# Per-expert row capacity of the routed feed-forward, and the split of tokens between the fixed expert blocks and the overflow blocks

A Trainium2 kernel in Tile, reviewed for correctness before it was run.

## The reference

~~~python
import numpy as np
import jax
import jax.numpy as jnp
def _softmax(x, axis=-1):
    return jax.nn.softmax(x, axis=axis)
def _gelu(x):
    return jax.nn.gelu(x, approximate=True)
def _silu(x):
    return jax.nn.silu(x)
def _sigmoid(x):
    return jax.nn.sigmoid(x)
def _layernorm(x, axis=-1, eps=1e-05):
    m = jnp.mean(x, axis=axis, keepdims=True)
    v = jnp.var(x, axis=axis, keepdims=True)
    return (x - m) / jnp.sqrt(v + eps)
def _scatter_add(tgt, idx, src, axis=0):
    return tgt.at[idx].add(src)
def _segment_sum(src, seg, n):
    return jax.ops.segment_sum(src, seg, n)
kernel_name = 'mk_seq_preln_d1_jaxref_r8_71c02e'
def setup_inputs(seed: int=0):
    np.random.seed(seed)
    _w = jnp.asarray
    def _L0_attn_setup():
        import jax, jax.numpy as jnp
        import numpy as np
        N_HEADS = 16
        N_KV_HEADS = 4
        MAX_TIMESCALE = 10000.0
        def rms_norm(x):
            var = jnp.mean(jnp.square(x.astype(jnp.float32)), axis=-1, keepdims=True)
            return (x * jax.lax.rsqrt(var + 1e-06)).astype(x.dtype)
        def rotate_half(x):
            x1, x2 = jnp.split(x, 2, axis=-1)
            return jnp.concatenate([-x2, x1], axis=-1)
        def sine_table(features, length):
            fraction = jnp.arange(0, features, 2, dtype=jnp.float32) / features
            inv_freq = 1.0 / MAX_TIMESCALE ** fraction
            sinusoid = jnp.arange(length, dtype=jnp.float32)[:, None] * inv_freq[None, :]
            sinusoid = jnp.concatenate([sinusoid, sinusoid], axis=-1)
            return (jnp.sin(sinusoid), jnp.cos(sinusoid))
        key = jax.random.key(seed)
        ks = jax.random.split(key, 5)
        B, T, C = (2, 128, 256)
        N, K = (N_HEADS, N_KV_HEADS)
        H = C // N
        init_std = np.sqrt(2.0 / (5.0 * C))
        wang_std = 2.0 / 24 / np.sqrt(N * H)
        x = jax.random.normal(ks[0], (B, T, C), dtype=jnp.float32)
        q_kernel = jax.random.normal(ks[1], (C, N * H), dtype=jnp.float32) * init_std
        k_kernel = jax.random.normal(ks[2], (C, K * H), dtype=jnp.float32) * init_std
        v_kernel = jax.random.normal(ks[3], (C, K * H), dtype=jnp.float32) * init_std
        out_kernel = jax.random.normal(ks[4], (N * H, C), dtype=jnp.float32) * wang_std
        return {'x': x, 'q_kernel': q_kernel, 'k_kernel': k_kernel, 'v_kernel': v_kernel, 'out_kernel': out_kernel}
    _L0_attn_in = _L0_attn_setup()
    def _L0_ffn_setup():
        import jax, jax.numpy as jnp
        import numpy as np
        TOP_K = 4
        key = jax.random.key(seed)
        ks = jax.random.split(key, 8)
        B, S, H = (1, 128, 256)
        E, I = (60, 176)
        I_SH = 704
        s = 0.02
        return {'hidden_states': jax.random.normal(ks[0], (B, S, H), jnp.float32), 'gate_w': jax.random.normal(ks[1], (E, H), jnp.float32) * s, 'shared_gate_w': jax.random.normal(ks[2], (1, H), jnp.float32) * s, 'w13': jax.random.normal(ks[3], (E, 2 * I, H), jnp.float32) * s, 'w2': jax.random.normal(ks[4], (E, H, I), jnp.float32) * s, 'se_gate_up_w': jax.random.normal(ks[5], (2 * I_SH, H), jnp.float32) * s, 'se_down_w': jax.random.normal(ks[6], (H, I_SH), jnp.float32) * s}
    _L0_ffn_in = _L0_ffn_setup()
    _d = {'L0_attn_x': _L0_attn_in['x'], 'L0_attn_q_kernel': _L0_attn_in['q_kernel'], 'L0_attn_k_kernel': _L0_attn_in['k_kernel'], 'L0_attn_v_kernel': _L0_attn_in['v_kernel'], 'L0_attn_out_kernel': _L0_attn_in['out_kernel'], 'L0_ffn_gate_w': _L0_ffn_in['gate_w'], 'L0_ffn_shared_gate_w': _L0_ffn_in['shared_gate_w'], 'L0_ffn_w13': _L0_ffn_in['w13'], 'L0_ffn_w2': _L0_ffn_in['w2'], 'L0_ffn_se_gate_up_w': _L0_ffn_in['se_gate_up_w'], 'L0_ffn_se_down_w': _L0_ffn_in['se_down_w']}
    _x0 = _d['L0_attn_x']
    _d['L0_attn_x'] = jax.random.normal(jax.random.fold_in(jax.random.key(seed), 1), (2, 1024, 256), dtype=_x0.dtype)
    del _x0
    return _d
def reference(L0_attn_x, L0_attn_q_kernel, L0_attn_k_kernel, L0_attn_v_kernel, L0_attn_out_kernel, L0_ffn_gate_w, L0_ffn_shared_gate_w, L0_ffn_w13, L0_ffn_w2, L0_ffn_se_gate_up_w, L0_ffn_se_down_w):
    def _L0_attn_ref(x, q_kernel, k_kernel, v_kernel, out_kernel):
        import jax, jax.numpy as jnp
        import numpy as np
        N_HEADS = 16
        N_KV_HEADS = 4
        MAX_TIMESCALE = 10000.0
        def rms_norm(x):
            var = jnp.mean(jnp.square(x.astype(jnp.float32)), axis=-1, keepdims=True)
            return (x * jax.lax.rsqrt(var + 1e-06)).astype(x.dtype)
        def rotate_half(x):
            x1, x2 = jnp.split(x, 2, axis=-1)
            return jnp.concatenate([-x2, x1], axis=-1)
        def sine_table(features, length):
            fraction = jnp.arange(0, features, 2, dtype=jnp.float32) / features
            inv_freq = 1.0 / MAX_TIMESCALE ** fraction
            sinusoid = jnp.arange(length, dtype=jnp.float32)[:, None] * inv_freq[None, :]
            sinusoid = jnp.concatenate([sinusoid, sinusoid], axis=-1)
            return (jnp.sin(sinusoid), jnp.cos(sinusoid))
        B, T, C = x.shape
        N, K = (N_HEADS, N_KV_HEADS)
        G = N // K
        H = C // N
        q = rms_norm(jnp.dot(x, q_kernel))
        k = rms_norm(jnp.dot(x, k_kernel))
        v = jnp.dot(x, v_kernel)
        q = q.reshape(B, T, K, G, H)
        k = k.reshape(B, T, K, H)
        v = v.reshape(B, T, K, H)
        sin, cos = sine_table(H, T)
        qcos = cos[None, :, None, None, :]
        qsin = sin[None, :, None, None, :]
        kcos = cos[None, :, None, :]
        ksin = sin[None, :, None, :]
        q = (q * qcos + rotate_half(q) * qsin).astype(x.dtype)
        k = (k * kcos + rotate_half(k) * ksin).astype(x.dtype)
        scale = jax.lax.rsqrt(jnp.array(H, dtype=jnp.float32)).astype(q.dtype)
        logits = jnp.einsum('btkgh,bskh->bkgts', q * scale, k)
        probs = jax.nn.softmax(logits.astype(jnp.float32), axis=-1).astype(logits.dtype)
        encoded = jnp.einsum('bkgts,bskh->btkgh', probs, v)
        encoded = encoded.reshape(B, T, N * H)
        return jnp.dot(encoded, out_kernel)
    def _L0_ffn_ref(hidden_states, gate_w, shared_gate_w, w13, w2, se_gate_up_w, se_down_w):
        import jax, jax.numpy as jnp
        import numpy as np
        TOP_K = 4
        orig_shape = hidden_states.shape
        E, H = gate_w.shape
        I = w2.shape[2]
        x = hidden_states.reshape(-1, H)
        M = x.shape[0]
        gu = x @ se_gate_up_w.T
        I_sh = se_down_w.shape[1]
        shared = jax.nn.silu(gu[:, :I_sh]) * gu[:, I_sh:] @ se_down_w.T
        shared = shared * jax.nn.sigmoid(x @ shared_gate_w.T)
        logits = x @ gate_w.T
        probs = jax.nn.softmax(logits.astype(jnp.float32), axis=-1)
        weights, sel = jax.lax.top_k(probs, TOP_K)
        cw = jnp.zeros((M, E), jnp.float32).at[jnp.arange(M)[:, None], sel].add(weights)
        def step(acc, ews):
            w13_e, w2_e, cw_e = ews
            gu_e = x @ w13_e.T
            h = jax.nn.silu(gu_e[:, :I]) * gu_e[:, I:]
            return (acc + cw_e[:, None] * (h @ w2_e.T), None)
        sparse, _ = jax.lax.scan(step, jnp.zeros((M, H), jnp.float32), (w13, w2, cw.T))
        return (shared + sparse).reshape(orig_shape)
    x = L0_attn_x
    x = x + _L0_attn_ref(_layernorm(x, axis=-1), L0_attn_q_kernel, L0_attn_k_kernel, L0_attn_v_kernel, L0_attn_out_kernel)
    x = x + _L0_ffn_ref(_layernorm(x, axis=-1), L0_ffn_gate_w, L0_ffn_shared_gate_w, L0_ffn_w13, L0_ffn_w2, L0_ffn_se_gate_up_w, L0_ffn_se_down_w)
    return x
_drawn_inputs = setup_inputs
def setup_inputs(seed=0):
    import zlib
    import numpy as np
    out = dict(_drawn_inputs(seed))
    spreads = {}
    factors = {'L0_attn_q_kernel': 8.0,
     'L0_attn_k_kernel': 8.0,
     'L0_attn_v_kernel': 8.0,
     'L0_attn_out_kernel': 8.0,
     'L0_ffn_gate_w': 8.0,
     'L0_ffn_shared_gate_w': 8.0,
     'L0_ffn_w13': 8.0,
     'L0_ffn_w2': 8.0,
     'L0_ffn_se_gate_up_w': 3.997,
     'L0_ffn_se_down_w': 4.004}
    for name, (base, spread) in spreads.items():
        noise = np.random.default_rng([zlib.crc32(name.encode()), seed]).standard_normal(out[name].shape)
        drawn = base * np.exp(spread * noise) if base else spread * noise
        out[name] = jnp.asarray(drawn.astype(out[name].dtype))
    for name, factor in factors.items():
        out[name] = (out[name] * factor).astype(out[name].dtype)
    return out
~~~

## The kernel before

This version passed the check below.

~~~python
from contextlib import ExitStack, contextmanager
import concourse.bass as bass
import concourse.tile as tile
from concourse import mybir
from concourse.masks import make_identity
from concourse._compat import with_exitstack
F32 = mybir.dt.float32
BF16 = mybir.dt.bfloat16
I32 = mybir.dt.int32
AF = mybir.ActivationFunctionType
ALU = mybir.AluOpType
AX = mybir.AxisListType
PSUM = bass.MemoryType.PSUM
P = 128
B, T, C = 2, 1024, 256
NT = B * T // P
TPB = T // P
NH, NKV, H = 16, 4, 16
G = NH // NKV
CC = C // P
QB = 512
E, I = 60, 176
ISH = 704
NC2 = -(-ISH // P)
TOPK = 4
IB = I - P
W1C = 2 * P + 64 + IB
LN_EPS = 1e-5
RMS_EPS = 1e-6
FB = 512
RB = 4
CAP = 208
SP = CAP // 2
OB = -(-(NT * P - CAP) // P)
EC = E * CAP
@with_exitstack
def attention_moe_kernel(
    ctx: ExitStack,
    tc: tile.TileContext,
    x: bass.AP,
    wqkv: bass.AP,
    wout: bass.AP,
    wgate: bass.AP,
    wexp: bass.AP,
    ws1: bass.AP,
    ws2: bass.AP,
    rope: bass.AP,
    sel: bass.AP,
    tri: bass.AP,
    out: bass.AP,
):
    nc = tc.nc
    xt = x.flatten_outer_dims().rearrange("(n p) c -> p n c", p=P)
    ot = out.flatten_outer_dims().rearrange("(n p) c -> p n c", p=P)
    const = ctx.enter_context(tc.tile_pool(name="const", bufs=1))
    small = ctx.enter_context(tc.tile_pool(name="small", bufs=4))
    acc = const.tile([P, NT, C], F32, name="acc")
    ident = const.tile([P, P], F32, name="ident")
    make_identity(nc, ident)
    ln_eps = const.tile([P, 1], F32, name="ln_eps")
    nc.vector.memset(ln_eps, LN_EPS)
    rms_eps = const.tile([P, 1], F32, name="rms_eps")
    nc.vector.memset(rms_eps, RMS_EPS)
    wgate_sb = const.tile([P, CC, E + 1], F32, name="wgate_sb")
    wpool = ctx.enter_context(tc.tile_pool(name="wpool", bufs=4))
    tri_sb = const.tile([P, P], F32, name="tri_sb")
    dram = ctx.enter_context(tc.tile_pool(name="dram", bufs=1, space=bass.MemoryType.DRAM))
    xg = dram.tile([EC + E * OB * P, C], F32, name="xg")
    yg = dram.tile([EC, C], F32, name="yg")
    yo = dram.tile([E * OB * P, C], F32, name="yo")
    def row_stats(src, mv, i):
        st = small.tile([P, nc.vector.BN_STATS_DIM], F32, tag="st", name=f"st{i}")
        nc.vector.bn_stats(st, src)
        nc.vector.bn_aggr(mv, st)
    def rstd_of(dst, var, eps, scale, n):
        sd = small.tile([P, n], F32, tag="sd", name="sd")
        nc.scalar.activation(sd, var, AF.Sqrt, bias=eps, scale=scale)
        nc.vector.reciprocal(dst, sd)
    with tc.tile_pool(name="aconst", bufs=1) as ac, tc.tile_pool(
        name="awork", bufs=2
    ) as aw, tc.tile_pool(name="probs", bufs=4) as pp, tc.tile_pool(
        name="ps_misc", bufs=2, space=PSUM
    ) as ps_misc, tc.tile_pool(name="ps_sc", bufs=2, space=PSUM) as ps_sc, tc.tile_pool(
        name="ps_av", bufs=2, space=PSUM
    ) as ps_av:
        for c in range(4):
            n = NT // 4
            nc.sync.dma_start(acc[:, c * n : (c + 1) * n, :], xt[:, c * n : (c + 1) * n, :])
        wqkv_sb = ac.tile([P, CC, NH * H + 2 * NKV * H], F32, name="wqkv_sb")
        nc.scalar.dma_start(wqkv_sb, wqkv.rearrange("(c p) n -> p c n", p=P))
        rope_sb = ac.tile([P, TPB, 2 * H], F32, name="rope_sb")
        nc.scalar.dma_start(rope_sb, rope)
        sel_sb = ac.tile([P, P], F32, name="sel_sb")
        nc.scalar.dma_start(sel_sb, sel)
        nc.scalar.dma_start(wgate_sb, wgate.rearrange("(c p) n -> p c n", p=P))
        nc.scalar.dma_start(tri_sb, tri)
        void = ac.tile([SP, 2, C], F32, name="void")
        nc.gpsimd.memset(void, 0.0)
        for e in range(E):
            rows = xg[e * CAP : (e + 1) * CAP, :].rearrange("(t p) c -> p t c", p=SP)
            nc.sync.dma_start(rows, void)
        wout_sb = ac.tile([P, NKV, C], F32, name="wout_sb")
        nc.gpsimd.memset(wout_sb, 0.0)
        wout_j = wout.rearrange("(g j h) c -> j h g c", g=NKV, j=G)
        for j in range(G):
            nc.scalar.dma_start(wout_sb[32 * j : 32 * j + H, :, :], wout_j[j])
        qpad = [ac.tile([P, NH, 32], F32, name=f"qpad{i}") for i in range(2)]
        kpad = [ac.tile([P, NKV, G, 32], F32, name=f"kpad{i}") for i in range(2)]
        for t in (*qpad, *kpad):
            nc.gpsimd.memset(t, 0.0)
        vaug = ac.tile([P, NT, NKV, 32], F32, name="vaug")
        nc.gpsimd.memset(vaug, 1.0)
        mv = ac.tile([P, NT, 2], F32, name="mv")
        rstd = ac.tile([P, NT], F32, name="rstd")
        ss = ac.tile([P, NT, 2], F32, name="ss")
        rqk = ac.tile([P, NT, 2], F32, name="rqk")
        qk = ac.tile([P, NT, (NH + NKV) * H], F32, name="qk")
        qT = ac.tile([P, NKV, NT * P], F32, name="qT")
        kT = ac.tile([P, NKV, NT * P], F32, name="kT")
        def project(b):
            tiles = range(b * TPB, (b + 1) * TPB)
            of_b = slice(b * TPB, (b + 1) * TPB)
            for i in tiles:
                row_stats(acc[:, i, :], mv[:, i, :], i)
            rstd_of(rstd[:, of_b], mv[:, of_b, 1], ln_eps, 1.0, TPB)
            for i in tiles:
                xn = aw.tile([P, C], F32, tag="xn", name=f"xn{i}")
                nc.vector.tensor_scalar(
                    xn, acc[:, i, :], mv[:, i, 0:1], rstd[:, i : i + 1], ALU.subtract, ALU.mult
                )
                tp = ps_misc.tile([P, CC, P], F32, tag="misc", name=f"xtp{i}")
                for c in range(CC):
                    nc.tensor.transpose(tp[:, c, :], xn[:, c * P : (c + 1) * P], ident)
                xnT = aw.tile([P, CC, P], F32, tag="xnT", name=f"xnT{i}")
                nc.scalar.copy(xnT, tp)
                pq = ps_misc.tile([P, 384], F32, tag="misc", name=f"pq{i}")
                for c in range(CC):
                    nc.tensor.matmul(
                        pq, lhsT=xnT[:, c, :], rhs=wqkv_sb[:, c, :], start=c == 0, stop=c == CC - 1
                    )
                nc.vector.tensor_copy(qk[:, i, :], pq[:, 0:320])
                nc.vector.tensor_copy(
                    vaug[:, i, :, 0:H], pq[:, 320:384].rearrange("p (k h) -> p k h", k=NKV)
                )
                sq = aw.tile([P, 320], F32, tag="sq", name=f"sq{i}")
                nc.scalar.activation(
                    sq[:, 0:256], qk[:, i, 0:256], AF.Square, accum_out=ss[:, i, 0:1]
                )
                nc.scalar.activation(
                    sq[:, 256:320], qk[:, i, 256:320], AF.Square, accum_out=ss[:, i, 1:2]
                )
            for s, n in ((0, NH * H), (1, NKV * H)):
                rstd_of(rqk[:, of_b, s], ss[:, of_b, s], rms_eps, 1.0 / n, TPB)
            for i in tiles:
                qn = aw.tile([P, NH + NKV, H], F32, tag="qn", name=f"qn{i}")
                qnf = qn.rearrange("p n h -> p (n h)")
                nc.vector.tensor_scalar_mul(qnf[:, 0:256], qk[:, i, 0:256], rqk[:, i, 0:1])
                nc.vector.tensor_scalar_mul(qnf[:, 256:320], qk[:, i, 256:320], rqk[:, i, 1:2])
                cs = rope_sb[:, i % TPB, :]
                n = NH + NKV
                hh = H // 2
                t1 = aw.tile([P, n, H], F32, tag="t1", name=f"t1_{i}")
                nc.vector.tensor_tensor(
                    t1, qn, cs[:, None, 0:H].to_broadcast([P, n, H]), ALU.mult
                )
                t2 = aw.tile([P, n, H], F32, tag="t2", name=f"t2_{i}")
                nc.gpsimd.tensor_tensor(
                    t2[:, :, 0:hh],
                    qn[:, :, hh:H],
                    cs[:, None, H : H + hh].to_broadcast([P, n, hh]),
                    ALU.mult,
                )
                nc.gpsimd.tensor_tensor(
                    t2[:, :, hh:H],
                    qn[:, :, 0:hh],
                    cs[:, None, H + hh : 2 * H].to_broadcast([P, n, hh]),
                    ALU.mult,
                )
                qp, kp = qpad[i % 2], kpad[i % 2]
                nc.vector.tensor_add(qp[:, :, 0:H], t1[:, 0:NH, :], t2[:, 0:NH, :])
                nc.vector.tensor_add(
                    kp[:, :, :, 0:H],
                    t1[:, NH:n, None, :].to_broadcast([P, NKV, G, H]),
                    t2[:, NH:n, None, :].to_broadcast([P, NKV, G, H]),
                )
                for src, dst, copy in (
                    (qp.rearrange("p (g j) h -> p g (j h)", g=NKV), qT, nc.scalar.copy),
                    (kp.rearrange("p g j h -> p g (j h)"), kT, nc.vector.tensor_copy),
                ):
                    tp = ps_misc.tile([P, NKV, P], F32, tag="misc", name=f"qtp{i}")
                    for g in range(NKV):
                        nc.tensor.transpose(tp[:, g, :], src[:, g, :], ident)
                    copy(dst[:, :, i * P : (i + 1) * P], tp)
        def attend(b):
            for qb in range(T // QB):
                t0 = b * T + qb * QB
                encT = aw.tile([P, NKV, QB], F32, tag="encT", name=f"encT{b}_{qb}")
                for g in range(NKV):
                    av = ps_av.tile([P, QB], F32, tag="av", name=f"av{b}_{qb}_{g}")
                    def scores(s):
                        s0 = (b * TPB + s) * P
                        es = []
                        for half in range(2):
                            sc = ps_sc.tile([P, 2, QB], F32, tag="sc", name="sc")
                            for jj in range(2):
                                r = 32 * (2 * half + jj)
                                nc.tensor.matmul(
                                    sc[:, jj, :],
                                    lhsT=kT[r : r + H, g, s0 : s0 + P],
                                    rhs=qT[r : r + H, g, t0 : t0 + QB],
                                    start=True,
                                    stop=True,
                                )
                            ex = pp.tile([P, 2, QB], F32, tag="ex", name="ex")
                            nc.scalar.activation(ex, sc, AF.Exp, scale=1.0 / H**0.5)
                            es.append(ex)
                        return es
                    def values(s, es):
                        for j in range(G):
                            nc.tensor.matmul(
                                av[32 * j : 32 * j + 32, :],
                                lhsT=vaug[:, b * TPB + s, g, :],
                                rhs=es[j // 2][:, j % 2, :],
                                start=s == 0,
                                stop=s == TPB - 1,
                            )
                    ahead = scores(0)
                    for s in range(TPB):
                        es = ahead
                        if s + 1 < TPB:
                            ahead = scores(s + 1)
                        values(s, es)
                    raw = aw.tile([P, QB], F32, tag="raw", name="raw")
                    nc.vector.tensor_copy(raw, av)
                    den = ps_misc.tile([P, QB], F32, tag="misc", name="den")
                    nc.tensor.matmul(den, lhsT=sel_sb, rhs=raw, start=True, stop=True)
                    rec = aw.tile([P, QB], F32, tag="rec", name="rec")
                    nc.vector.reciprocal(rec, den)
                    nc.vector.tensor_mul(encT[:, g, :], raw, rec)
                for t in range(QB // P):
                    i = t0 // P + t
                    po = ps_misc.tile([P, C], F32, tag="misc", name=f"po{i}")
                    for g in range(NKV):
                        nc.tensor.matmul(
                            po,
                            lhsT=encT[:, g, t * P : (t + 1) * P],
                            rhs=wout_sb[:, g, :],
                            start=g == 0,
                            stop=g == NKV - 1,
                        )
                    nc.vector.tensor_add(acc[:, i, :], po, acc[:, i, :])
        for b in range(B):
            project(b)
        for b in range(B):
            attend(b)
    fconst = ctx.enter_context(tc.tile_pool(name="fconst", bufs=1))
    x2T = fconst.tile([P, CC, NT * P], F32, name="x2T")
    ws1_sb = fconst.tile([P, CC, 2 * ISH], F32, name="ws1_sb")
    nc.sync.dma_start(ws1_sb, ws1.rearrange("(c p) n -> p c n", p=P))
    ws2_sb = fconst.tile([P, NC2, C], F32, name="ws2_sb")
    nc.sync.dma_start(ws2_sb, ws2.rearrange("(c p) n -> p c n", p=P))
    xs = fconst.tile([P, NT, C], F32, name="xs")
    wk = fconst.tile([P, NT, TOPK], F32, name="wk")
    sg = fconst.tile([P, NT], F32, name="sg")
    at = fconst.tile([P, NT, 8], F32, name="at")
    idx = fconst.tile([P, NT, TOPK], I32, name="idx")
    idr = fconst.tile([P, NT, TOPK], I32, name="idr")
    wkr = fconst.tile([P, NT, TOPK], F32, name="wkr")
    cnt = fconst.tile([P, E], F32, name="cnt")
    nblk = fconst.tile([1, E + 1], I32, name="nblk")
    base = fconst.tile([P, E], F32, name="base")
    base2 = fconst.tile([P, E], F32, name="base2")
    rowno = fconst.tile([P, OB], F32, name="rowno")
    scatters = []
    with tc.tile_pool(name="rconst", bufs=1) as rc, tc.tile_pool(
        name="rwork", bufs=3
    ) as rw, tc.tile_pool(name="ps_r", bufs=2, space=PSUM) as ps_r:
        nc.gpsimd.iota(
            base, [[CAP, E]], base=1, channel_multiplier=0, allow_small_or_imprecise_dtypes=True
        )
        nc.gpsimd.iota(
            base2,
            [[OB * P - CAP, E]],
            base=EC - CAP,
            channel_multiplier=0,
            allow_small_or_imprecise_dtypes=True,
        )
        nc.gpsimd.iota(
            rowno,
            [[P, OB]],
            base=CAP,
            channel_multiplier=1,
            allow_small_or_imprecise_dtypes=True,
        )
        tri_b = rc.tile([P, P], BF16, name="tri_b")
        nc.vector.tensor_copy(tri_b, tri_sb)
        ones_b = rc.tile([P, P], BF16, name="ones_b")
        nc.gpsimd.memset(ones_b, 1.0)
        pad = rc.tile([P, 4, 8 - TOPK], F32, name="pad")
        for f in range(8 - TOPK):
            nc.gpsimd.memset(pad[:, :, f : f + 1], -1.0 - f)
        took = rc.tile([P, NT, E], BF16, name="took")
        before = rc.tile([P, NT + 1, E], BF16, name="before")
        nc.gpsimd.memset(before[:, 0, :], 0.0)
        mv2 = rc.tile([P, NT, 2], F32, name="mv2")
        rstd2 = rc.tile([P, NT], F32, name="rstd2")
        for i in range(NT):
            row_stats(acc[:, i, :], mv2[:, i, :], i)
        rstd_of(rstd2, mv2[:, :, 1], ln_eps, 1.0, NT)
        for n in range(NT // RB):
            tiles = range(n * RB, (n + 1) * RB)
            lg = ps_r.tile([P, RB, 64], F32, tag="lg", name=f"lg{n}")
            for t, i in enumerate(tiles):
                xn = xs[:, i, :]
                nc.vector.tensor_scalar(
                    xn,
                    acc[:, i, :],
                    mv2[:, i, 0:1],
                    rstd2[:, i : i + 1],
                    ALU.subtract,
                    ALU.mult,
                )
                tp = ps_r.tile([P, CC, P], F32, tag="tp2", name=f"tp2_{i}")
                for c in range(CC):
                    nc.tensor.transpose(tp[:, c, :], xn[:, c * P : (c + 1) * P], ident)
                cols = slice(i * P, (i + 1) * P)
                nc.scalar.copy(x2T[:, :, cols], tp)
                for c in range(CC):
                    nc.tensor.matmul(
                        lg[:, t, 0 : E + 1],
                        lhsT=x2T[:, c, cols],
                        rhs=wgate_sb[:, c, :],
                        start=c == 0,
                        stop=c == CC - 1,
                    )
            of_n = slice(n * RB, (n + 1) * RB)
            nc.vector.tensor_copy(sg[:, of_n], lg[:, :, E])
            nmx = small.tile([P, RB], F32, tag="nmx", name=f"nmx{n}")
            nc.vector.tensor_reduce(nmx, lg[:, :, 0:E], AX.X, ALU.max)
            ex = rw.tile([P, RB, E], F32, tag="rex", name=f"rex{n}")
            nc.vector.tensor_tensor(
                ex, lg[:, :, 0:E], nmx[:, :, None].to_broadcast([P, RB, E]), ALU.subtract
            )
            nc.scalar.activation(ex, ex, AF.Exp)
            sm = small.tile([P, RB], F32, tag="sm", name=f"sm{n}")
            nc.vector.tensor_reduce(sm, ex, AX.X, ALU.add)
            nc.vector.reciprocal(sm, sm)
            pr = rw.tile([P, RB, E + 4], F32, tag="pr", name=f"pr{n}")
            nc.vector.tensor_mul(
                pr[:, :, 0:E], ex, sm[:, :, None].to_broadcast([P, RB, E])
            )
            nc.gpsimd.tensor_copy(pr[:, :, E : E + 4], pad)
            top = rw.tile([P, RB, 8], F32, tag="top", name=f"top{n}")
            for t in range(RB):
                nc.vector.max(top[:, t, :], pr[:, t, 0:E])
            nc.vector.tensor_copy(top[:, :, TOPK:8], pad)
            rest = rw.tile([P, RB, E + 4], F32, tag="rest", name=f"rest{n}")
            for t in range(RB):
                nc.vector.match_replace(rest[:, t, :], top[:, t, :], pr[:, t, :], 0.0)
            cw = rw.tile([P, RB, E], F32, tag="cw", name=f"cw{n}")
            nc.vector.tensor_sub(cw, pr[:, :, 0:E], rest[:, :, 0:E])
            mk = rw.tile([P, RB, E], F32, tag="mk", name=f"mk{n}")
            nc.vector.tensor_single_scalar(mk, cw, 0.0, ALU.is_gt)
            nc.gpsimd.tensor_copy(took[:, of_n, :], mk)
            pos = ps_r.tile([P, RB, 64], F32, tag="pos", name=f"pos{n}")
            for t, i in enumerate(tiles):
                nc.gpsimd.tensor_add(before[:, i + 1, :], before[:, i, :], took[:, i, :])
                nc.tensor.matmul(
                    pos[:, t, 0:E], lhsT=tri_b, rhs=took[:, i, :], start=True, stop=False
                )
                nc.tensor.matmul(
                    pos[:, t, 0:E], lhsT=ones_b, rhs=before[:, i, :], start=False, stop=True
                )
            slot = rw.tile([P, RB, E], F32, tag="slot", name=f"slot{n}")
            nc.vector.tensor_tensor(
                slot, pos[:, :, 0:E], base[:, None, :].to_broadcast([P, RB, E]), ALU.add
            )
            more = rw.tile([P, RB, E], F32, tag="more", name=f"more{n}")
            nc.vector.scalar_tensor_tensor(
                more,
                pos[:, :, 0:E],
                CAP - 0.5,
                base2[:, None, :].to_broadcast([P, RB, E]),
                ALU.is_gt,
                ALU.mult,
            )
            nc.vector.tensor_add(slot, slot, more)
            nc.vector.tensor_mul(slot, slot, mk)
            hit = rw.tile([P, E], F32, tag="hit", name=f"hit{n}")
            for t, i in enumerate(tiles):
                nc.vector.max(at[:, i, :], slot[:, t, :])
                for k in range(TOPK):
                    nc.vector.scalar_tensor_tensor(
                        hit,
                        slot[:, t, :],
                        at[:, i, k : k + 1],
                        cw[:, t, :],
                        ALU.is_equal,
                        ALU.mult,
                        accum_out=wk[:, i, k : k + 1],
                    )
            a4 = at[:, of_n, 0:TOPK]
            none = rw.tile([P, RB, TOPK], F32, tag="none", name=f"none{n}")
            nc.vector.tensor_scalar(none, a4, 0.0, 1e6, ALU.is_equal, ALU.mult)
            nc.vector.scalar_tensor_tensor(idx[:, of_n, :], a4, -1.0, none, ALU.add, ALU.add)
            in_1 = rw.tile([P, RB, TOPK], F32, tag="in_1", name=f"in_1_{n}")
            nc.vector.tensor_single_scalar(in_1, a4, EC + 0.5, ALU.is_lt)
            nc.vector.tensor_mul(wkr[:, of_n, :], in_1, wk[:, of_n, :])
            nc.vector.tensor_mul(in_1, in_1, a4)
            nc.vector.tensor_scalar(idr[:, of_n, :], in_1, -1.0, 0.0, ALU.add, ALU.max)
            for i in tiles:
                for k in range(TOPK):
                    s = nc.gpsimd.indirect_dma_start(
                        out=xg[:, :],
                        out_offset=bass.IndirectOffsetOnAxis(ap=idx[:, i, k : k + 1], axis=0),
                        in_=xs[:, i, :],
                        in_offset=None,
                        bounds_check=EC + E * OB * P - 1,
                        oob_is_err=False,
                    )
                    if scatters:
                        tc.declare_no_dep(s.ins, group="scatter", reason="rows of their own")
                    tc.add_to_no_dep_group("scatter", s.ins)
                    scatters.append(s)
        nc.scalar.activation(sg, sg, AF.Sigmoid)
        tot = ps_r.tile([P, E], F32, tag="tot", name="tot")
        nc.tensor.matmul(tot, lhsT=ones_b, rhs=before[:, NT, :], start=True, stop=True)
        nc.vector.tensor_copy(cnt, tot)
        more = rc.tile([1, E, OB], F32, name="more")
        nc.vector.tensor_tensor(
            more,
            cnt[0:1, :, None].to_broadcast([1, E, OB]),
            rowno[0:1, None, :].to_broadcast([1, E, OB]),
            ALU.is_gt,
        )
        over = rc.tile([1, E + 1], F32, name="over")
        nc.vector.tensor_reduce(over[:, 0:E], more, AX.X, ALU.add)
        nc.vector.tensor_reduce(over[:, E : E + 1], over[:, 0:E], AX.X, ALU.max)
        nc.vector.tensor_copy(nblk, over)
    def shared(blocks, sw, ps_sg, ps_so):
        def shared_up(n):
            tok = slice(n * FB, (n + 1) * FB)
            hs = sw.tile([P, NC2, FB], F32, tag="hs", name=f"hs{n}")
            nc.gpsimd.memset(hs[64:P, NC2 - 1, :], 0.0)
            for m in range(NC2):
                last = m == NC2 - 1
                ps = []
                for part in range(1 if last else 2):
                    p = ps_sg.tile([P, FB], F32, tag=f"sg{part}", name=f"sg{n}_{m}_{part}")
                    c0 = (2 * m + part) * P
                    for c in range(CC):
                        nc.tensor.matmul(
                            p,
                            lhsT=ws1_sb[:, c, c0 : c0 + P],
                            rhs=x2T[:, c, tok],
                            start=c == 0,
                            stop=c == CC - 1,
                        )
                    ps.append(p)
                r = 64 if last else P
                nc.scalar.activation(hs[0:r, m, :], ps[0][0:r, :], AF.Silu)
                nc.vector.tensor_mul(
                    hs[0:r, m, :], hs[0:r, m, :], ps[0][64:P, :] if last else ps[1]
                )
            return hs
        def shared_down(n, hs):
            for t in range(FB // P):
                i = n * (FB // P) + t
                po = ps_so.tile([P, C], F32, tag="so", name=f"so{i}")
                for m in range(NC2):
                    nc.tensor.matmul(
                        po,
                        lhsT=hs[:, m, t * P : (t + 1) * P],
                        rhs=ws2_sb[:, m, :],
                        start=m == 0,
                        stop=m == NC2 - 1,
                    )
                nc.vector.scalar_tensor_tensor(
                    acc[:, i, :], po, sg[:, i : i + 1], acc[:, i, :], ALU.mult, ALU.add
                )
        ahead = None
        for n in blocks:
            h = shared_up(n)
            if ahead is not None:
                shared_down(*ahead)
            ahead = (n, h)
        shared_down(*ahead)
    @contextmanager
    def shared_pools():
        with tc.tile_pool(name="swork", bufs=2) as sw, tc.tile_pool(
            name="ps_sg", bufs=2, space=PSUM
        ) as ps_sg, tc.tile_pool(name="ps_so", bufs=2, space=PSUM) as ps_so:
            yield sw, ps_sg, ps_so
    blocks = range(NT * P // FB)
    half = len(blocks) // 2
    with shared_pools() as pools:
        shared(blocks[:half], *pools)
    def up(xT, w, h, n, ps_gu, name):
        ps = {}
        for part, c0, m in (("ga", 0, P), ("ua", P, P), ("gub", 2 * P, 64 + IB)):
            ps[part] = ps_gu.tile([P, P * 2], F32, tag=part, name=f"{part}{name}")
            for c in range(CC):
                nc.tensor.matmul(
                    ps[part][0:m, 0:n],
                    lhsT=w[:, c * W1C + c0 : c * W1C + c0 + m],
                    rhs=xT[:, c, 0:n],
                    start=c == 0,
                    stop=c == CC - 1,
                )
        nc.scalar.activation(h[:, 0, 0:n], ps["ga"][:, 0:n], AF.Silu)
        nc.vector.tensor_mul(h[:, 0, 0:n], h[:, 0, 0:n], ps["ua"][:, 0:n])
        nc.scalar.activation(h[0:IB, 1, 0:n], ps["gub"][64 : 64 + IB, 0:n], AF.Silu)
        nc.vector.tensor_mul(h[0:IB, 1, 0:n], h[0:IB, 1, 0:n], ps["gub"][0:IB, 0:n])
    hbuf = [fconst.tile([P, 2, CAP], F32, name=f"hbuf{i}") for i in range(3)]
    for h in hbuf:
        nc.gpsimd.memset(h, 0.0)
    with tc.tile_pool(name="ework", bufs=4) as ew, tc.tile_pool(
        name="ps_x", bufs=1, space=PSUM
    ) as ps_x, tc.tile_pool(name="ps_gu", bufs=2, space=PSUM) as ps_gu, tc.tile_pool(
        name="ps_y", bufs=1, space=PSUM
    ) as ps_y:
        def fetch(e):
            w = wpool.tile([P, CC * W1C + 2 * C], F32, tag="w", name=f"w{e}")
            nc.sync.dma_start(w, wexp[e])
            xe = ew.tile([SP, 2, C], F32, tag="xe", name=f"xe{e}")
            nc.sync.dma_start(
                xe, xg[e * CAP : (e + 1) * CAP, :].rearrange("(t p) c -> p t c", p=SP)
            )
            return w, xe
        def first(e, w, xe):
            tp = ps_x.tile([P, CC, CAP], F32, tag="tpe", name=f"tpe{e}")
            for t in range(2):
                for c in range(CC):
                    nc.tensor.transpose(
                        tp[:, c, t * SP : (t + 1) * SP],
                        xe[:, t, c * P : (c + 1) * P],
                        ident[0:SP, 0:SP],
                    )
            xT = ew.tile([P, CC, CAP], F32, tag="xT", name=f"xT{e}")
            nc.vector.tensor_copy(xT, tp)
            h = hbuf[e % 3]
            up(xT, w, h, CAP, ps_gu, f"{e}")
            return h
        def second(e, w, h):
            po = ps_y.tile([SP, 2, C], F32, tag="ye", name=f"ye{e}")
            ys = ew.tile([SP, 2, C], F32, tag="ys", name=f"ys{e}")
            for t in range(2):
                for k in range(2):
                    nc.tensor.matmul(
                        po[:, t, :],
                        lhsT=h[:, k, t * SP : (t + 1) * SP],
                        rhs=w[:, CC * W1C + k * C : CC * W1C + (k + 1) * C],
                        start=k == 0,
                        stop=k == 1,
                    )
            nc.scalar.copy(ys, po)
            nc.scalar.dma_start(
                yg[e * CAP : (e + 1) * CAP, :].rearrange("(t p) c -> p t c", p=SP), ys
            )
        def over_block(e, j, w):
            r0 = nc.snap((e * OB + j) * P)
            xo = ew.tile([P, C], F32, tag="xo", bufs=1, name="xo")
            nc.sync.dma_start(xo, xg[bass.ds(r0 + EC, P), :])
            ok = small.tile([P, 1], I32, tag="ok", name="ok")
            nc.vector.tensor_tensor(
                ok, rowno[:, bass.ds(j, 1)], cnt[:, bass.ds(e, 1)], ALU.is_lt
            )
            xz = ew.tile([P, C], F32, tag="xz", bufs=1, name="xz")
            nc.gpsimd.memset(xz, 0.0)
            nc.vector.copy_predicated(xz, ok.to_broadcast([P, C]), xo)
            tp = ps_x.tile([P, CC, P], F32, tag="tpe", name="tpe_o")
            for c in range(CC):
                nc.tensor.transpose(tp[:, c, :], xz[:, c * P : (c + 1) * P], ident)
            xT = ew.tile([P, CC, P], F32, tag="xT", name="xT_o")
            nc.scalar.copy(xT, tp)
            h = hbuf[0]
            up(xT, w, h, P, ps_gu, "_o")
            po = ps_y.tile([P, C], F32, tag="ye", name="ye_o")
            for k in range(2):
                nc.tensor.matmul(
                    po,
                    lhsT=h[:, k, 0:P],
                    rhs=w[:, CC * W1C + k * C : CC * W1C + (k + 1) * C],
                    start=k == 0,
                    stop=k == 1,
                )
            ys = ew.tile([P, C], F32, tag="ys", name="ys_o")
            nc.vector.tensor_copy(ys, po)
            nc.sync.dma_start(yo[bass.ds(r0, P), :], ys)
        ahead = None
        for e in range(E):
            w, xe = fetch(e)
            h = first(e, w, xe)
            if ahead is not None:
                second(*ahead)
            ahead = (e, w, h)
        second(*ahead)
        most = nc.values_load(nblk[0:1, E : E + 1], min_val=0, max_val=OB)
        with tc.If(most > 0):
            with tc.For_i(0, E) as e:
                n_e = nc.values_load(nblk[0:1, bass.ds(e, 1)], min_val=0, max_val=OB)
                with tc.If(n_e > 0):
                    w = wpool.tile([P, CC * W1C + 2 * C], F32, tag="w", name="w_o")
                    nc.sync.dma_start(w, wexp[bass.ds(e, 1)].rearrange("o p c -> p (o c)"))
                    with tc.For_i(0, n_e) as j:
                        over_block(e, j, w)
            for i in range(NT):
                a4 = at[:, i, 0:TOPK]
                far = small.tile([P, TOPK], F32, tag="far", name="far")
                nc.vector.tensor_scalar(far, a4, EC + 0.5, 1e6, ALU.is_lt, ALU.mult)
                ido = small.tile([P, TOPK], I32, tag="ido", name="ido")
                nc.vector.scalar_tensor_tensor(ido, a4, -1.0 - EC, far, ALU.add, ALU.add)
                for k in range(TOPK):
                    got = ew.tile([P, C], F32, tag="xz", bufs=1, name="got_o")
                    nc.vector.memset(got, 0.0)
                    nc.gpsimd.indirect_dma_start(
                        out=got,
                        out_offset=None,
                        in_=yo[:, :],
                        in_offset=bass.IndirectOffsetOnAxis(ap=ido[:, k : k + 1], axis=0),
                        bounds_check=E * OB * P - 1,
                        oob_is_err=False,
                    )
                    nc.vector.scalar_tensor_tensor(
                        acc[:, i, :], got, wk[:, i, k : k + 1], acc[:, i, :], ALU.mult, ALU.add
                    )
    with tc.tile_pool(name="gwork", bufs=4) as gw, shared_pools() as pools:
        shared(blocks[half:], *pools)
        for i in range(NT):
            got = gw.tile([P, TOPK, C], F32, tag="got", name=f"got{i}")
            for k in range(TOPK):
                nc.gpsimd.indirect_dma_start(
                    out=got[:, k, :],
                    out_offset=None,
                    in_=yg[:, :],
                    in_offset=bass.IndirectOffsetOnAxis(ap=idr[:, i, k : k + 1], axis=0),
                )
                nc.vector.scalar_tensor_tensor(
                    acc[:, i, :], got[:, k, :], wkr[:, i, k : k + 1], acc[:, i, :],
                    ALU.mult, ALU.add,
                )
            if i % RB == RB - 1:
                of_n = slice(i + 1 - RB, i + 1)
                nc.sync.dma_start(ot[:, of_n, :], acc[:, of_n, :])
def _laid_out(inputs):
    import numpy as np
    a = {k.split("_", 2)[2]: np.asarray(v) for k, v in inputs.items()}
    w13, w2, se13, se2 = a["w13"], a["w2"], a["se_gate_up_w"], a["se_down_w"]
    gate, up = w13[:, :I].transpose(0, 2, 1), w13[:, I:].transpose(0, 2, 1)
    w1 = np.zeros((E, C, W1C), np.float32)
    w1[:, :, 0:P] = gate[:, :, :P]
    w1[:, :, P : 2 * P] = up[:, :, :P]
    w1[:, :, 2 * P : 2 * P + IB] = up[:, :, P:]
    w1[:, :, 2 * P + 64 :] = gate[:, :, P:]
    wexp = np.zeros((E, P, CC * W1C + 2 * C), np.float32)
    for c in range(CC):
        wexp[:, :, c * W1C : (c + 1) * W1C] = w1[:, c * P : (c + 1) * P]
    w2t = w2.transpose(0, 2, 1)
    wexp[:, :, CC * W1C : CC * W1C + C] = w2t[:, :P]
    wexp[:, :IB, CC * W1C + C :] = w2t[:, P:]
    parts = []
    for m in range(NC2):
        of_m = slice(m * P, min((m + 1) * P, ISH))
        parts += [se13[:ISH][of_m], se13[ISH:][of_m]]
    ws1 = np.concatenate(parts).T
    ws2 = np.zeros((NC2 * P, C), np.float32)
    ws2[:ISH] = se2.T
    fraction = np.arange(0, H, 2, dtype=np.float32) / np.float32(H)
    inv_freq = np.float32(1.0) / np.float32(10000.0) ** fraction
    angle = np.arange(T, dtype=np.float32)[:, None] * inv_freq[None, :]
    sin, cos = np.sin(angle), np.cos(angle)
    rope = np.concatenate([cos, cos, -sin, sin], 1).astype(np.float32)
    m = np.arange(P)
    sel = (m[:, None] == 32 * (m[None, :] // 32) + H).astype(np.float32)
    return {
        "x": a["x"],
        "wqkv": np.concatenate([a["q_kernel"], a["k_kernel"], a["v_kernel"]], 1),
        "wout": a["out_kernel"],
        "wgate": np.concatenate([a["gate_w"], a["shared_gate_w"]]).T,
        "wexp": wexp,
        "ws1": ws1,
        "ws2": ws2,
        "rope": rope.reshape(TPB, P, 2 * H).transpose(1, 0, 2),
        "sel": sel,
        "tri": np.triu(np.ones((P, P), np.float32), 1),
    }
def kernel(**inputs):
    import numpy as np
    import concourse.bacc as bacc
    from concourse.bass_utils import run_bass_kernel_spmd
    nc = bacc.Bacc("TRN2", target_bir_lowering=False, num_devices=1)
    arrays, args = {}, []
    for name, a in _laid_out(inputs).items():
        a = np.ascontiguousarray(a)
        arrays[f"in_{name}_dram"] = a
        args.append(
            nc.dram_tensor(
                f"in_{name}_dram", a.shape, mybir.dt.from_np(a.dtype), kind="ExternalInput"
            ).ap()
        )
    args.append(nc.dram_tensor("out_0_dram", (B, T, C), F32, kind="ExternalOutput").ap())
    with tile.TileContext(nc) as tc:
        attention_moe_kernel(tc, *args)
    r = run_bass_kernel_spmd(nc, [arrays], core_ids=[0])
    return r.results[0]["out_0_dram"]
~~~

## The change

The change reduces the number of rows every expert always processes from 208 to 128, so each fixed block is two halves of 64 rows. Gathers, transposes, up-projections and stores in the static expert loop shrink accordingly. Tokens beyond the first 128 of an expert go to the overflow region of `xg`. They are handled by the existing dynamic loop in 128-row blocks, and their results are added from `yo`.

~~~diff
--- before.py
+++ after.py
@@ -28,9 +28,9 @@
 LN_EPS = 1e-5
 RMS_EPS = 1e-6
 FB = 512
 RB = 4
-CAP = 208
+CAP = 128
 SP = CAP // 2
 OB = -(-(NT * P - CAP) // P)
 EC = E * CAP
 @with_exitstack
~~~

## The check

The check is the build for the chip, then a run in the instruction-level simulator with its race detector on. The run must end, and the outputs must be finite and agree with the reference within bounds. The ways it can end:

A. it passes
B. a data race: two accesses to the same memory (SBUF, PSUM or DRAM) that nothing orders, a PSUM bank conflict among them
C. a semaphore race: a wait that different increments can meet, or an increment or clear that is not ordered with a wait and can change what the wait sees
D. deadlock or hang: instructions wait on each other for ever, whether the build finds the cycle, the simulator stops, or the run times out
E. NaN or inf turns up in an output or on the way
F. wrong values: finite, but they differ from the reference by more than the check allows
G. a read of memory that was never written or still holds another tile's data, or an access out of bounds
H. the build refuses the kernel: no space, an operand or instruction that the hardware rules do not allow, or a check of the builder such as low-precision accumulation
I. the chip stops the program with an error

## The review, before the run

**What the constant moves.** `SP` becomes 64 and `EC` becomes 60·128 = 7680. `OB = -(-(NT * P - CAP) // P)` is ceil(1920/128) = 15, as before. 2048 tokens with four choices make 8192 rows over 60 experts, about 136.5 each. At least one expert must now exceed 128, so `with tc.If(most > 0)` is certainly taken. At 208 it may never have run, so it needs a full trace.

**Slot arithmetic.** `pos` is a 0-based exclusive count. The bf16 operands hold 0/1 and counts up to 16, so the sums are exact.
- Near slot: pos + 1 + 128e.
- Far slot, when pos > 127.5: adding `base2` = 7552 + 1792e gives 1 + 7680 + 1920e + (pos − 128). After the −1 this is row pos − 128 of that expert's overflow area.
- The largest index is 122879, which equals the `bounds_check`. fp32 holds all of these exactly.

**Block counts.** `rowno` row 0 is 128 + 128b. A count of 128 gives zero blocks, 129 gives one, 2048 gives 15. The last read is rows 122752 to 122879, inside `xg`.

**Static path.** `void` [64,2,256] covers all 128 rows per expert, so every `xe` row is written. The transposes use `ident[0:SP, 0:SP]` with 64 input partitions. Each `yg` row is stored.

**Capacity.** `tpe` is 1 KiB, `ye` 2 KiB, and the three `ps_gu` tags with two buffers take six banks: eight banks in all. SBUF use only shrinks.

**Smaller `hbuf`.** `over_block` uses `h[:, k, 0:P]`, and CAP = 128 is exactly enough. Rows 48 to 127 of the second half stay zero from the memset, because `up` writes only `h[0:IB, 1, 0:n]`.

**Unwritten overflow rows.** `void` does not cover the overflow area, so `xo` brings in NaN beyond the expert's count. `ok` is `rowno[:, j] < cnt[:, e]`, true on exactly the scattered rows. `copy_predicated(xz, ok..., xo)` selects into a zeroed tile instead of multiplying, so NaN does not reach the transpose. Only a check that objects to the load itself would fail here, or one that objects to the NaN in `xo` as an operand of `copy_predicated`.

**Gather back.** For near slots `ido` is at least 1e6 − 7680 = 992320, above the bound 115199, so the row is skipped and `got` keeps its memset zero. For far slots it is a row that `over_block` stored. `wkr` is zero for far slots and `idr` is clamped to row 0, a finite `yg` row. Each choice therefore contributes once.

**Ordering.**
- Scatters follow the zero fill and precede `xe` and `xo` through the dependencies on `xg`. The scatters are exempt only from each other, and their rows are distinct.
- `yo` stores precede the gathers through the `yo` tile.
- `xo` and `xz` have one buffer, and the loop's full back-edge barrier separates trips. `got_o` reuses the `xz` tag, and its memset waits for the previous reader.
- `ido` rotates over four buffers. The indirect DMA's offset read is tracked, as it must be for `idx` and `idr`.
- The `acc` additions inside and after the `If` are on VectorE and are ordered as accesses to one tile.

**PSUM.** `po[:, 0, :]` and `po[:, 1, :]` share a bank. The first group stops before the second starts. The Trainium skill page "PSUM — Partial Sum Buffer" says a start clears bits, not data, so the first half survives.

**Build.** The dynamic branch was already built in the passing version, and only sizes differ. A new slot deadlock or refused operand is unlikely.

**Numerics.** Overflow rows use the same fp32 arithmetic in a different summation order. The difference is negligible.

**Least trusted place.** The dynamic overflow block deserves the least trust: the load of partly unwritten `xg` rows into `xo`, then nested runtime loops that the old capacity may have left idle. The code masks that data correctly, and no index or ordering fault was found.

Chances: A 74%, B 6%, C 2%, D 3%, E 5%, F 4%, G 4%, H 1%, I 1%.

Forecast: A

## The result

The version produced NaN or inf.

~~~text
NonfiniteError: xg_78 has 26112 nan elements, 79.6875%
~~~

## The repair

A later version passed the same check. Against the failing version:

~~~diff
--- before.py
+++ after.py
@@ -29,7 +29,7 @@
 RMS_EPS = 1e-6
 FB = 512
 RB = 4
-CAP = 128
+CAP = 208
 SP = CAP // 2
 OB = -(-(NT * P - CAP) // P)
 EC = E * CAP
@@ -496,9 +496,10 @@
     with shared_pools() as pools:
         shared(blocks[:half], *pools)
     def up(xT, w, h, n, ps_gu, name):
-        ps = {}
+        ab = ps_gu.tile([P, 2, P * 2], F32, tag="gua", name=f"gua{name}")
+        ps = {"ga": ab[:, 0, :], "ua": ab[:, 1, :]}
+        ps["gub"] = ps_gu.tile([P, P * 2], F32, tag="gub", name=f"gub{name}")
         for part, c0, m in (("ga", 0, P), ("ua", P, P), ("gub", 2 * P, 64 + IB)):
-            ps[part] = ps_gu.tile([P, P * 2], F32, tag=part, name=f"{part}{name}")
             for c in range(CC):
                 nc.tensor.matmul(
                     ps[part][0:m, 0:n],
@@ -515,9 +516,9 @@
     for h in hbuf:
         nc.gpsimd.memset(h, 0.0)
     with tc.tile_pool(name="ework", bufs=4) as ew, tc.tile_pool(
-        name="ps_x", bufs=1, space=PSUM
+        name="ps_x", bufs=2, space=PSUM
     ) as ps_x, tc.tile_pool(name="ps_gu", bufs=2, space=PSUM) as ps_gu, tc.tile_pool(
-        name="ps_y", bufs=1, space=PSUM
+        name="ps_y", bufs=2, space=PSUM
     ) as ps_y:
         def fetch(e):
             w = wpool.tile([P, CC * W1C + 2 * C], F32, tag="w", name=f"w{e}")
@@ -527,7 +528,7 @@
                 xe, xg[e * CAP : (e + 1) * CAP, :].rearrange("(t p) c -> p t c", p=SP)
             )
             return w, xe
-        def first(e, w, xe):
+        def turned(e, xe):
             tp = ps_x.tile([P, CC, CAP], F32, tag="tpe", name=f"tpe{e}")
             for t in range(2):
                 for c in range(CC):
@@ -538,9 +539,7 @@
                     )
             xT = ew.tile([P, CC, CAP], F32, tag="xT", name=f"xT{e}")
             nc.vector.tensor_copy(xT, tp)
-            h = hbuf[e % 3]
-            up(xT, w, h, CAP, ps_gu, f"{e}")
-            return h
+            return xT
         def second(e, w, h):
             po = ps_y.tile([SP, 2, C], F32, tag="ye", name=f"ye{e}")
             ys = ew.tile([SP, 2, C], F32, tag="ys", name=f"ys{e}")
@@ -587,14 +586,21 @@
             ys = ew.tile([P, C], F32, tag="ys", name="ys_o")
             nc.vector.tensor_copy(ys, po)
             nc.sync.dma_start(yo[bass.ds(r0, P), :], ys)
-        ahead = None
-        for e in range(E):
-            w, xe = fetch(e)
-            h = first(e, w, xe)
-            if ahead is not None:
-                second(*ahead)
-            ahead = (e, w, h)
-        second(*ahead)
+        with tc.manual_schedule(engines={mybir.EngineType.PE}):
+            w, xe = fetch(0)
+            xT = turned(0, xe)
+            ahead = None
+            for e in range(E):
+                h = hbuf[e % 3]
+                up(xT, w, h, CAP, ps_gu, f"{e}")
+                behind = (e, w, h)
+                if e + 1 < E:
+                    w, xe = fetch(e + 1)
+                    xT = turned(e + 1, xe)
+                if ahead is not None:
+                    second(*ahead)
+                ahead = behind
+            second(*ahead)
         most = nc.values_load(nblk[0:1, E : E + 1], min_val=0, max_val=OB)
         with tc.If(most > 0):
             with tc.For_i(0, E) as e:
~~~

## Which parts matter

Each of these was run through the same check:

- only the part of the repair at lines 32 to 32 (from `CAP = 128`) of the failing version: passed the check
- only the part of the repair at lines 499 to 501 (from `ps = {}`) of the failing version: produced NaN or inf, as before
- only the part of the repair at lines 518 to 520 (from `name="ps_x", bufs=1, space=PSUM`) of the failing version: was refused by the build ("ValueError: Not enough space for pool "ps_y" with 4 kb per partition, max_allocated=0 in MemoryType.PSUM. There was 0 banks left /   Pool allocated at kernel.py:519 /   line 703, in kernel: attention_moe_kernel(tc, *args)")
- only the part of the repair at lines 541 to 543 (from `h = hbuf[e % 3]`) of the failing version: produced NaN or inf, as before

## Why

**The arithmetic of the message.** 26112 is 79.6875% of 32768, and 32768 is 128·256, one block of `xg` rows. 26112/256 is 102 rows of NaN, which leaves 26 written rows. That is a partly filled 128-row block.

**Which read it is.** Two reads of `xg` have this size at `CAP = 128`: the static `xe` load and the overflow load.

- `void` is [64, 2, 256] and is stored to rows `e * CAP : (e + 1) * CAP` for every expert, so every static row is written before `xe` reads it.
- No store fills the overflow area, rows 7680 and up. Only the scatters write there, and only rows that a token received.
- `nc.sync.dma_start(xo, xg[bass.ds(r0 + EC, P), :])` always reads 128 of those rows. The simulator fills unwritten memory with NaN.

So the failing read is the `xo` load of a block with 26 tokens. An expert with 154 tokens gives this in its first block, and one with 282 gives it in its second. The message does not say which expert, but the pass at 208 speaks against 282, which would leave a partly filled block there too.

**Why the constant exposes it.** 2048 tokens with four choices make 8192 rows. Sixty static blocks of 128 hold 7680, so at least 512 rows must overflow and the `If` must be entered. The load is clean only if every overflow is an exact multiple of 128. At 208 the static blocks hold 12480 rows. That version passed, so most likely no expert exceeded 208 and the branch was skipped. The counts are not printed.

**What happens after the load.** `nc.vector.copy_predicated(xz, ok.to_broadcast([P, C]), xo)` takes only the rows below `cnt` into a zeroed tile, so by the code the NaN would not reach the output. The check names `xg`, the source of the load, so the mask comes too late for it.

**The repair.** `CAP = 208` alone passed, so it is the part that decides. For this input it most likely keeps the overflow path from running. `over_block` still loads unwritten rows, so the line avoids the fault and does not cure it. An input with an expert above 208 would probably meet the same report (not run).

The rest concerns scheduling and PSUM. Merging `ga` and `ua` into one tile, and the edit to `return xT`, each left the NaN as before. The two larger `bufs` alone were refused: `ps_gu` takes six banks and `ps_x` two, which leaves none for `ps_y`. `tc.manual_schedule` was not listed as a part of its own, but the pass of `CAP = 208` alone shows that it is not needed.

**A cure at 128, not run.** Either write zeros to the overflow rows before the scatters, or load only the rows that the expert owns into a zeroed tile.

The evidence does not settle whether the remainder of the overflow path gives right values, because no run is shown to get past such a load.

## On a chip

By the code, this load should do no harm on a chip: the rows exist in `xg`, and `copy_predicated` selects only scattered rows into a zeroed tile, so stale bytes in the others are dropped. This rests on the code alone; no chip run is shown.

## The review in hindsight

The review found the cause and chose another letter. It wrote that "`void` does not cover the overflow area, so `xo` brings in NaN beyond the expert's count", and then closed the point with "Only a check that objects to the load itself would fail here." It treated that kind of check as improbable and gave E 5%, although the check words E as NaN or inf "in an output or on the way".

Its own remark that at 208 the branch "may never have run" was sound. If the branch was idle, the passing version was no evidence that a partly unwritten load is tolerated.

The numbers were also at hand. 8192 rows against 60·128 = 7680 force at least 512 into the overflow area. Unless every expert's excess is a multiple of 128, some `xo` load must read rows that nothing wrote. With unwritten memory filled with NaN, this put NaN on the way in every other case, and left the mask as the only defence, after the load.

## What to carry to other kernels

When a capacity constant shrinks, compare the total demand with the new total capacity. Here 8192 rows against 7680 made a dynamic branch certain to run, and a pass at the old size was no evidence that the branch had ever run.

For each fixed-size load from a scattered buffer, list which rows are written on every path. A mask after the load does not help if the check reports NaN in the source of the load, so fill the rows first or load only the written ones.
